# A change to a kernel

A Trainium2 kernel in Tile for eight cores. Each change is traced through the code before it is run; then its result is given, and at the end why.

## The inputs

From the reference program:

~~~python
kernel_name = 'mk_macaron_d1_jaxref_r8_d9d753'
~~~

The reference program's inputs, by name, type and shape, before any split over the cores:

~~~text
L0_attn_x: bfloat16 [32, 256, 128]
L0_attn_Wq: bfloat16 [128, 128]
L0_attn_Wk: bfloat16 [128, 128]
L0_attn_Wv: bfloat16 [128, 128]
L0_attn_Wo: bfloat16 [128, 128]
L0_attn_bo: bfloat16 [128]
L0_ffn_ln1_g: bfloat16 [128]
L0_ffn_ln1_b: bfloat16 [128]
L0_ffn_Wqkv: bfloat16 [128, 384]
L0_ffn_Wproj: bfloat16 [128, 128]
L0_ffn_ln2_g: bfloat16 [128]
L0_ffn_ln2_b: bfloat16 [128]
L0_ffn_Wgate: bfloat16 [128, 8]
L0_ffn_W1: bfloat16 [8, 128, 512]
L0_ffn_b1: bfloat16 [8, 512]
L0_ffn_W2: bfloat16 [8, 512, 128]
L0_ffn_b2: bfloat16 [8, 128]
~~~

## The kernel

This version passes the check below. Lines that stand in the diff are not repeated here, as marked.

~~~python
import math
import ml_dtypes
import numpy as np
import concourse.bass as bass
from concourse import mybir
from concourse.kernels.custom_comms.mesh import tile_mesh_allgather_device
dt = mybir.dt
AF = mybir.ActivationFunctionType
ALU = mybir.AluOpType
AX = mybir.AxisListType
F32, F16, BF16 = dt.float32, dt.float16, dt.bfloat16
GROUP = [list(range(8))]
EPS = 1e-5
CAPACITY = 2048.0
def input_shard_spec():
# ... lines 16 to 42 stand in the diff
    out = outs[0]
    PS = bass.MemoryType.PSUM
    cf_d = nc.inline_tensor(_f32_consts(), name="cf32")
    cb_d = nc.inline_tensor(_bf16_consts(), name="cbf16")
# ... lines 47 to 65 stand in the diff
            nc.sync.dma_start(out=xin[j][:], in_=xd[:, 4 * j : 4 * j + 4, :])
        rows = cp.tile([36, 128], BF16, name="rows")
        for i, k in enumerate(["L0_ffn_ln1_g", "L0_ffn_ln1_b", "L0_ffn_ln2_g", "L0_ffn_ln2_b"]):
            nc.sync.dma_start(out=rows[32 + i : 33 + i, :], in_=ins[k][:].rearrange("(o d) -> o d", o=1))
# ... lines 70 to 82 stand in the diff
        wg = cp.tile([128, 8], BF16, name="wg")
# ... lines 84 to 91 stand in the diff
        for i, k in enumerate(["L0_attn_Wq", "L0_attn_Wk", "L0_attn_Wv", "L0_attn_Wo"]):
            nc.sync.dma_start(out=wa[:, i, :], in_=ins[k][:, :])
        w1 = cp.tile([128, 8, 512], BF16, name="w1")
        w2 = cp.tile([128, 8, 4, 128], BF16, name="w2")
        def load_experts():
            for e in range(0, 8, 2):
                nc.sync.dma_start(
                    out=w1[:, e : e + 2, :], in_=ins["L0_ffn_W1"][e : e + 2, :, :].rearrange("e d f -> d e f")
                )
                nc.sync.dma_start(
                    out=w2[:, e : e + 2, :, :],
                    in_=ins["L0_ffn_W2"][e : e + 2, :, :].rearrange("e (c f) d -> f e c d", f=128),
# ... lines 104 to 138 stand in the diff
        V.tensor_copy(cols[:], prow[:])
# ... lines 140 to 153 stand in the diff
        order = mybir.DependencyInfo(mybir.DependencyClass.NoSync, mybir.DependencyReason.DATA)
        table = {"exp": None, "gelu": None}
        def act(kind, *args, **kw):
            ins_ = S.activation(*args, **kw)
            other = table["gelu" if kind == "exp" else "exp"]
            if other is not None:
                tc.add_manual_dep(ins_.ins, other.ins.name, order, reason="one activation table at a time")
            table[kind] = ins_
        def stats(src):
            st = mp.tile([128, 4, 6], F32, tag="bst", name="bst")
            mv = mp.tile([128, 4, 2], F32, tag="mv", name="mv")
            for t in range(4):
                V.bn_stats(st[:, t, :], src[:, t, :])
                V.bn_aggr(mv[:, t, :], st[:, t, :])
            ve = mp.tile([128, 4], F32, tag="ve", name="ve")
            V.tensor_scalar(out=ve[:], in0=mv[:, :, 1], scalar1=EPS, scalar2=None, op0=ALU.add)
            r = mp.tile([128, 4], F32, tag="r", name="r")
            G.tensor_tensor(out=r[:], in0=ve[:], in1=nhalf[:, 0:4], op=ALU.pow)
            return mv, r
        def normalize(dst, src, mv, r):
            for t in range(4):
                V.tensor_scalar(
                    out=dst[:, t, :], in0=src[:, t, :], scalar1=mv[:, t, 0:1], scalar2=r[:, t : t + 1],
                    op0=ALU.subtract, op1=ALU.mult,
                )
        def transposed(src, gcol, bcol, j):
            d16 = sp.tile([128, 512], F16, name=f"h16_{j}")
            dlo = sp.tile([128, 512], F16, name=f"hlo_{j}")
# ... lines 182 to 188 stand in the diff
                S.copy(d32[:], p[:])
            V.tensor_copy(d16[:], d32[:])
            G.tensor_tensor(out=dlo[:], in0=d32[:], in1=d16[:], op=ALU.subtract)
            return d16, dlo
# ... lines 193 to 362 stand in the diff
        bc = lambda a: a.rearrange("p (t o) -> p t o", o=1).to_broadcast([128, 4, 8])
        ew = expw.rearrange("p (o e) -> p o e", o=1).to_broadcast([128, 4, 8])
        def route(j, h16, hlo):
            pg = psm.tile([128, 4, 8], F32, tag="m", name="pg")
            for t in range(4):
                ts_ = slice(128 * t, 128 * t + 128)
                T.matmul(pg[:, t, :], h16[:, ts_], wg[:], start=True, stop=False)
                T.matmul(pg[:, t, :], hlo[:, ts_], wg[:], start=False, stop=True)
            lg = tl("lg")
            V.tensor_copy(lg[:], pg[:])
            mx1 = mp.tile([128, 4], F32, tag="mx1", name="mx1")
            V.tensor_reduce(out=mx1[:], in_=lg[:], axis=AX.X, op=ALU.max)
            ex = tl("ex")
            V.tensor_tensor(out=ex[:], in0=lg[:], in1=bc(mx1[:]), op=ALU.subtract)
            ee = tl("ee")
            act("exp", ee[:], ex[:], AF.Exp)
            sm = mp.tile([128, 4], F32, tag="sm", name="sm")
            V.tensor_reduce(out=sm[:], in_=ee[:], axis=AX.X, op=ALU.add)
            rs_ = mp.tile([128, 4], F32, tag="rs_", name="rs_")
            V.reciprocal(rs_[:], sm[:])
            def onehot(src, mxv, tag):
                w = tl(tag + "w")
                V.tensor_tensor(out=w[:], in0=src, in1=bc(mxv), op=ALU.is_equal)
                V.tensor_tensor(out=w[:], in0=w[:], in1=ew, op=ALU.mult)
                wm = mp.tile([128, 4], F32, tag=tag + "m", name=tag + "m")
                V.tensor_reduce(out=wm[:], in_=w[:], axis=AX.X, op=ALU.max)
                oh = tl(tag + "o")
                V.tensor_tensor(out=oh[:], in0=w[:], in1=bc(wm[:]), op=ALU.is_equal)
                return oh
            oh1 = onehot(lg[:], mx1[:], "o1")
            l2 = tl("l2")
            V.scalar_tensor_tensor(out=l2[:], in0=oh1[:], scalar=-3e38, in1=lg[:], op0=ALU.mult, op1=ALU.add)
            mx2 = mp.tile([128, 4], F32, tag="mx2", name="mx2")
            V.tensor_reduce(out=mx2[:], in_=l2[:], axis=AX.X, op=ALU.max)
            oh2 = onehot(l2[:], mx2[:], "o2")
            mkb = mp.tile([128, 4, 8], BF16, tag=f"mkb{j}", name="mkb")
            V.tensor_tensor(out=mkb[:], in0=oh1[:], in1=oh2[:], op=ALU.add)
            ge = mp.tile([128, 4, 8], F32, tag=f"ge{j}", name="ge")
            V.tensor_tensor(out=ge[:], in0=ee[:], in1=bc(rs_[:]), op=ALU.mult)
            V.tensor_tensor(out=ge[:], in0=ge[:], in1=mkb[:], op=ALU.mult)
            return ge, mkb
        def drop_over_capacity(ge, mkb):
            tot = psm.tile([128, 8], F32, tag="m", name="tot")
            for t in range(8):
                T.matmul(tot[:], oneb, mkb[t // 4][:, t % 4, :], start=t == 0, stop=t == 7)
            mine = mp.tile([128, 8], F32, tag="mine", name="mine")
            V.tensor_copy(mine[:], tot[:])
            every = mp.tile([128, 8, 8], F32, tag="every", name="every")
            tile_mesh_allgather_device(tc, every[:], mine[:], "R p f -> S p R f", replica_groups=GROUP)
            pcs = []
            for j in range(2):
                pc = psm.tile([128, 4, 8], F32, tag="m", name="pc")
                T.matmul(pc[:], trib, mkb[j][:], start=True, stop=False)
                for d in range(1, 4):
                    T.matmul(pc[:, d:4, :], oneb, mkb[j][:, 0 : 4 - d, :], start=False, stop=j == 0 and d == 3)
                if j:
                    for t in range(4):
                        T.matmul(
                            pc[:], oneb, mkb[0][:, t : t + 1, :].to_broadcast([128, 4, 8]), start=False, stop=t == 3
                        )
                cn = mp.tile([128, 4, 8], F32, tag=f"cn{j}", name="cn")
                V.tensor_copy(cn[:], pc[:])
                pcs.append(cn)
            wev = mp.tile([128, 8, 8], F32, tag="wev", name="wev")
            V.tensor_tensor(out=wev[:], in0=every[:], in1=rkm[:].rearrange("p (r e) -> p r e", r=8), op=ALU.mult)
            off = mp.tile([128, 8], F32, tag="off", name="off")
            V.tensor_reduce(out=off[:], in_=wev[:].rearrange("p r e -> p e r"), axis=AX.X, op=ALU.add)
            lim = mp.tile([128, 1, 8], F32, tag="lim", name="lim")
            V.tensor_scalar(out=lim[:, 0, :], in0=off[:], scalar1=-1.0, scalar2=CAPACITY, op0=ALU.mult, op1=ALU.add)
            for j in range(2):
                keep = tl("keep")
# ... lines 434 to 439 stand in the diff
                    ph = pst.tile([128, 512], F32, tag="st", name="ph")
                    T.matmul(ph[:], w1[:, e, 128 * c : 128 * c + 128], h16[:], start=True, stop=True)
# ... lines 442 to 450 stand in the diff
                        op0=ALU.mult, op1=ALU.add,
                    )
        def ffn(finish):
            xn = [sp.tile([128, 4, 128], F32, name=f"xn{j}") for j in range(2)]
            ge, mkb, h2 = {}, {}, {}
            def prep(j):
                mv, r1 = stats(x[j])
                r2 = mp.tile([128, 4], F32, tag="r2", name="r2")
                V.tensor_tensor(out=r2[:], in0=r1[:], in1=r1[:], op=ALU.mult)
                V.tensor_tensor(out=r2[:], in0=r2[:], in1=mv[:, :, 1], op=ALU.mult)
                V.tensor_scalar(out=r2[:], in0=r2[:], scalar1=EPS, scalar2=None, op0=ALU.add)
                r3 = mp.tile([128, 4], F32, tag="r3", name="r3")
                G.tensor_tensor(out=r3[:], in0=r2[:], in1=nhalf[:, 0:4], op=ALU.pow)
                r12 = mp.tile([128, 4], F32, tag="r12", name="r12")
                V.tensor_tensor(out=r12[:], in0=r1[:], in1=r3[:], op=ALU.mult)
                xh = wp.tile([128, 4, 128], F32, tag="xh", name="xh")
                normalize(xh, x[j], mv, r12)
                h = transposed(xh, g1c, be1c, j)
                normalize(xn[j], x[j], mv, r1)
                return h
            def emit(b, py):
                j, bb = divmod(b, 2)
                xs = xn[j][:, 2 * bb : 2 * bb + 2, :]
                V.tensor_tensor(out=xs, in0=xs, in1=py[:], op=ALU.add)
                if bb == 1:
                    mv2, rr = stats(xn[j])
                    xh = wp.tile([128, 4, 128], F32, tag="xh", name="xh")
                    normalize(xh, xn[j], mv2, rr)
                    h2[j] = transposed(xh, g2c, be2c, j)
                    ge[j], mkb[j] = route(j, *h2[j])
            attention(prep, True, wproj[:], None, emit)
            drop_over_capacity(ge, mkb)
            for j in range(2):
                experts(j, h2[j][0], xn[j], ge[j])
                finish(j, xn[j])
        def finish_first(j, xn):
            V.scalar_tensor_tensor(out=x[j][:], in0=xn[:], scalar=0.5, in1=x[j][:], op0=ALU.mult, op1=ALU.add)
        load_experts()
        ffn(finish_first)
        def prep_mid(j):
            mv, r1 = stats(x[j])
            xh = wp.tile([128, 4, 128], F32, tag="xh", name="xh")
            normalize(xh, x[j], mv, r1)
            return transposed(xh, None, None, j)
        def emit_mid(b, py):
            j, bb = divmod(b, 2)
            xs = x[j][:, 2 * bb : 2 * bb + 2, :]
            V.tensor_tensor(out=xs, in0=xs, in1=py[:], op=ALU.add)
        attention(prep_mid, False, wa[:, 3, :], bo[0:1, :], emit_mid)
        od = out[:, :, :].rearrange("(r b) (q p) d -> p r (b q) d", r=8, p=128)
        def finish_last(j, xn):
            xo = sp.tile([128, 512], BF16, name=f"xo{j}")
# ... lines 503 to 510 stand in the diff
                    out=od[:, r, 4 * j : 4 * j + 4, :], in_=gat[:, r, :].rearrange("p (t d) -> p t d", t=4)
                )
        ffn(finish_last)
~~~

## The check

Each version is built for the chip and then run in the instruction-level simulator with its race detector on. The run must end, and the outputs must be finite and agree with the reference within bounds. A version can fail by a data race, a semaphore race, a deadlock, NaN or inf, wrong values, a read of memory that it has not written, or a refusal by the build. The simulator fills memory that was never written with NaN and refuses most reads of bytes that still belong to an earlier tile. Tile gives a tile its slot at its first write; tiles of one tag take their slots in the order in which the code first writes them, while other ready work may be reordered; a deadlock over slots is found when the kernel is built. The race detector takes semaphore waits and drains, with what follows from them, as order. Queue order serves between TensorE's matmuls and transposes, except in the row-tile case below; on another engine it does not order a compute instruction's write after an earlier compute instruction's read, whatever the distance. It also counts as data races, when nothing orders them, two engines on one PSUM bank and 32-partition quadrant, reads included; two matmuls from different row tiles of one tiling mode into one bank and quadrant; and two Pool instructions in which different Q7 cores both read or both write the same 16 partitions, the cores being counted from each operand's start partition. A wait on an engine's compute instruction covers its earlier compute instructions. Most reads of SBUF or PSUM bytes last written under another tensor's name are refused, padding included.

## Change 1, to the kernel above

~~~diff
--- before.py
+++ after.py
@@ -16,27 +16,32 @@
     return {"L0_attn_x": (("core_a", "core_b", "hbm"), None, None)}
 def _f32_consts():
     p = np.arange(128)
-    i = p % 8
-    f = i % 4
+    f = (p % 64) // 8 % 4
     inv = (1.0 / 10000.0 ** (np.arange(0, 8, 2, dtype=np.float32) / np.float32(8.0))).astype(np.float32)
     ang = np.arange(256, dtype=np.float32)[None, :] * inv[f][:, None]
     cos, sin = np.cos(ang), np.sin(ang)
     sc = np.float32(1.0 / math.sqrt(8.0))
     ident = np.eye(128, dtype=np.float32)
-    rowmask = ((p[:, None] % 32) // 8 == np.arange(4)[None, :]).astype(np.float32)
     expw = np.tile(8.0 - np.arange(8, dtype=np.float32), (128, 1))
-    return np.concatenate([cos * sc, sin * sc, cos, sin, ident, rowmask, expw], axis=1).astype(np.float32)
+    return np.concatenate([cos * sc, sin * sc, cos, sin, ident, expw], axis=1).astype(np.float32)
 def _bf16_consts():
     p = np.arange(128)
     ident = np.eye(128)
-    diag = np.where(p[None, :] <= p[:, None], 0.0, -1e30)
     tri = (p[:, None] <= p[None, :]).astype(np.float64)
     ones = np.ones((128, 128))
-    return np.concatenate([ident, np.tile(diag, (1, 4)), tri, ones, np.tile(diag.T, (1, 4))], axis=1).astype(ml_dtypes.bfloat16)
-def _ksel():
-    return (
-        np.eye(32, 4, dtype=np.float16)[:, None, :, None] * np.ones((1, 1, 1, 512), dtype=np.float16)
-    )
+    return np.concatenate([ident, tri, ones], axis=1).astype(ml_dtypes.bfloat16)
+BIG = 60000.0
+def _f16_consts():
+    sel = np.zeros((128, 4, 2, 64))
+    for hp in range(2):
+        sel[48 + hp, :, hp, :] = 1.0
+    r = np.arange(64)
+    sel[64:, :, :] = BIG * np.eye(64)[:, None, None, :]
+    tq = np.zeros((128, 64))
+    tk = np.zeros((128, 64))
+    tq[64:] = -BIG * (r[None, :] < r[:, None])
+    tk[64:] = -BIG * (r[None, :] > r[:, None])
+    return np.concatenate([sel.reshape(128, 512), tq, tk], axis=1).astype(np.float16)
 def kernel(tc, ins, outs):
     nc = tc.nc
     V, S, G, T = nc.vector, nc.scalar, nc.gpsimd, nc.tensor
@@ -47,19 +52,22 @@
     rk_d = nc.inline_tensor(
         np.repeat((np.arange(8)[None, :] < np.arange(8)[:, None]).astype(np.float32), 8, axis=1), name="rkmask"
     )
-    ks_d = nc.inline_tensor(_ksel(), name="kselc")
+    ch_d = nc.inline_tensor(_f16_consts(), name="cf16")
     with (
         tc.tile_pool(name="const", bufs=1) as cp,
         tc.tile_pool(name="state", bufs=1) as sp,
         tc.tile_pool(name="work", bufs=2) as wp,
-        tc.tile_pool(name="small", bufs=3) as mp,
-        tc.tile_pool(name="pp", bufs=4) as pp,
+        tc.tile_pool(name="work1", bufs=1) as w1p,
+        tc.tile_pool(name="small", bufs=2) as mp,
         tc.tile_pool(name="psm", bufs=2, space=PS) as psm,
         tc.tile_pool(name="pst", bufs=3, space=PS) as pst,
-        tc.tile_pool(name="psx", bufs=3, space=PS) as psx,
+        tc.tile_pool(name="psx", bufs=2, space=PS) as psx,
+        tc.tile_pool(name="pso", bufs=1, space=PS) as pso,
     ):
-        cb = cp.tile([128, 128 * 11], BF16, name="cb")
+        cb = cp.tile([128, 128 * 3], BF16, name="cb")
         nc.scalar.dma_start(out=cb[:], in_=cb_d[:, :])
+        ch = cp.tile([128, 640], F16, name="ch")
+        nc.scalar.dma_start(out=ch[:], in_=ch_d[:, :])
         xin = [cp.tile([128, 4, 128], BF16, name=f"xin{j}") for j in range(2)]
         xd = ins["L0_attn_x"][:, :, :].rearrange("b (q p) d -> p (b q) d", p=128)
         for j in range(2):
@@ -70,13 +78,13 @@
         nc.sync.dma_start(out=rows[0:32, :], in_=ins["L0_ffn_b1"][:, :].rearrange("e (c f) -> (e c) f", f=128))
         wqkv = cp.tile([128, 384], BF16, name="wqkv")
         nc.scalar.dma_start(out=wqkv[:], in_=ins["L0_ffn_Wqkv"][:, :])
-        cf = cp.tile([128, 1024 + 128 + 4 + 8], F32, name="cf")
+        cf = cp.tile([128, 1024 + 128 + 8], F32, name="cf")
         nc.scalar.dma_start(out=cf[:, 1024:], in_=cf_d[:, 1024:])
         nc.scalar.dma_start(out=cf[:, 0:1024], in_=cf_d[:, 0:1024])
-        qst = [cp.tile([128, 4, 512], F16, name=f"qst{j}") for j in range(2)]
-        kst = [cp.tile([128, 4, 4, 512], F16, name=f"kst{j}") for j in range(2)]
-        for j in range(2):
-            nc.sync.dma_start(out=kst[j][96:128, :, :, :], in_=ks_d[:, :, :, :].to_broadcast([32, 4, 4, 512]))
+        qd = [cp.tile([128, 2, 8, 512], F16, name=f"qd{j}") for j in range(2)]
+        kz = [cp.tile([128, 8, 8, 2, 64], F16, name=f"kz{j}") for j in range(2)]
+        kd = [cp.tile([128, 2, 8, 512], F16, name="kd")] * 2
+        qz = [cp.tile([128, 8, 8, 2, 64], F16, name="qz")] * 2
         wa = cp.tile([128, 4, 128], BF16, name="wa")
         wproj = cp.tile([128, 128], BF16, name="wproj")
         nc.sync.dma_start(out=wproj[:], in_=ins["L0_ffn_Wproj"][:, :])
@@ -84,8 +92,10 @@
         nc.sync.dma_start(out=wg[:], in_=ins["L0_ffn_Wgate"][:, :])
         bo = cp.tile([1, 128], BF16, name="bo")
         nc.sync.dma_start(out=bo[:], in_=ins["L0_attn_bo"][:].rearrange("(o d) -> o d", o=1))
-        b2 = cp.tile([1, 8 * 128], BF16, name="b2")
-        nc.sync.dma_start(out=b2[:], in_=ins["L0_ffn_b2"][:, :].rearrange("e d -> (e d)").rearrange("(o d) -> o d", o=1))
+        b2 = cp.tile([32, 4, 128], BF16, name="b2")
+        G.memset(b2[:], 0.0)
+        for t in range(4):
+            nc.sync.dma_start(out=b2[8 * t : 8 * t + 8, t, :], in_=ins["L0_ffn_b2"][:, :])
         pid = nc.sync.partition_id()
         rkm = cp.tile([128, 64], F32, name="rkm")
         nc.sync.dma_start(out=rkm[:], in_=rk_d[bass.ds(pid, 1), :].to_broadcast([128, 64]))
@@ -104,35 +114,37 @@
                 )
         cosq, sinq, cosk, sink = (cf[:, 256 * i : 256 * (i + 1)] for i in range(4))
         id32 = cf[:, 1024:1152]
-        rowmask = cf[:, 1152:1156]
-        expw = cf[:, 1156:1164]
+        expw = cf[:, 1152:1160]
         idb = cb[:, 0:128]
-        mask4 = cb[:, 128:640]
-        trib = cb[:, 640:768]
-        oneb = cb[:, 768:896]
-        maskT4 = cb[:, 896:1408]
+        trib = cb[:, 128:256]
+        oneb = cb[:, 256:384]
         for i in range(24):
-            warm = psx.tile([128, 512], F32, tag="mx", name="warm")
-            T.matmul(warm[:], idb, mask4, start=True, stop=True)
+            warm = psx.tile([128, 384], F32, tag="mx", name="warm")
+            T.matmul(warm[:], idb, cb[:], start=True, stop=True)
+        zsel = ch[:, 0:512].rearrange("p (o c) -> p o c", o=1).to_broadcast([128, 16, 512])
         for j in range(2):
-            z = kst[j][0:96, :, :, :].rearrange("p a b t -> p (a b t)").bitcast(F32)
-            if j == 0:
-                V.memset(z[:, 0:2560], 0.0)
-                G.memset(z[:, 2560:4096], 0.0)
-            else:
-                G.memset(z, 0.0)
-            G.memset(qst[j][96:128, :, :].rearrange("p a t -> p (a t)").bitcast(F32), 0.0)
+            e_ = V if j == 0 else G
+            for d, c0 in ((kd[j], 576), (qd[j], 512))[j:]:
+                m = ch[:, c0 : c0 + 64].rearrange("p (o c) -> p o c", o=1).to_broadcast([128, 64, 64])
+                e_.tensor_copy(d[:, 0, :, :].rearrange("p a (b t) -> p (a b) t", t=64), m)
+                e_.memset(d[:, 1, :, :].rearrange("p a t -> p (a t)").bitcast(F32), 0.0)
+            for d in (qz[j], kz[j])[j:]:
+                dd = d[:].rearrange("p a b h t -> p (a b h t)").rearrange("p (u c) -> p u c", c=512)
+                (V.tensor_copy if j == 0 else S.copy)(dd, zsel)
         id16 = cp.tile([128, 128], F16, name="id16")
         V.tensor_copy(id16[:], idb)
         nhalf = cp.tile([128, 8], F32, name="nhalf")
         V.memset(nhalf[:], -0.5)
-        nm16 = [cp.tile([128, 2, 4, 32], F16, name=f"nm16_{i}") for i in range(2)]
-        for t_ in nm16:
-            V.memset(t_[:], 0.0)
-        scr = [nc.dram_tensor(f"scr{i}", [4, 128, 512], F16) for i in range(6)]
-        vaug = [cp.tile([128, 4, 16, 9], F16, name=f"vaug{j}") for j in range(2)]
+        scr = [nc.dram_tensor(f"scr{i}", [2, 2, 3, 8, 8, 512], F16) for i in range(6)]
+        mscr = [nc.dram_tensor(f"mscr{i}", [2, 8, 4, 64], F16) for i in range(12)]
+        vz = [cp.tile([128, 2, 4, 8, 18], F16, name=f"vz{j}") for j in range(2)]
         for j in range(2):
-            V.memset(vaug[j][:], 1.0)
+            G.memset(vz[j][:].rearrange("p a b c d -> p (a b c d)").bitcast(F32), 0.0)
+            for hp in range(2):
+                G.memset(vz[j][64 * hp : 64 * hp + 64, :, :, :, 9 * hp + 8 : 9 * hp + 9], 1.0)
+        prob = [cp.tile([128, 6 * 512], F16, name=f"prob{i}") for i in range(3)]
+        for t_ in prob:
+            G.memset(t_[:, 2048:3072].bitcast(F32), 0.0)
         prow = psm.tile([128, 36], BF16, tag="m", name="prow")
         T.transpose(prow[:], rows[:], idb[0:36, 0:36])
         cols = cp.tile([128, 36], F32, name="cols")
@@ -140,14 +152,25 @@
         b1c = cols[:, 0:32].rearrange("p (e c) -> p e c", e=8)
         g1c, be1c, g2c, be2c = (cols[:, 32 + i : 33 + i] for i in range(4))
         wv4 = wqkv[:].rearrange("p (h s i) -> p h s i", s=3, i=8)
+        perm = lambda a: a.rearrange("p (h i c) -> p h i c", h=2, i=8)
         wqr = cp.tile([128, 4, 128], BF16, name="wqr")
         wvf = cp.tile([128, 128], BF16, name="wvf")
+        wap = cp.tile([128, 2, 128], BF16, name="wap")
         V.tensor_copy(wvf[:].rearrange("p (h i) -> p h i", i=8), wv4[:, :, 2, :])
+        wv5 = wqkv[:].rearrange("p (c h s i) -> p s h i c", h=2, s=3, i=8)
         for j in range(2):
-            V.tensor_copy(wqr[:, 2 * j, :].rearrange("p (h i) -> p h i", i=8), wv4[:, :, j, :])
-            r = wqr[:, 2 * j + 1, :].rearrange("p (h i) -> p h i", i=8)
-            V.tensor_scalar(out=r[:, :, 0:4], in0=wv4[:, :, j, 4:8], scalar1=-1.0, scalar2=None, op0=ALU.mult)
-            V.tensor_copy(r[:, :, 4:8], wv4[:, :, j, 0:4])
+            r = perm(wqr[:, 2 * j + 1, :])
+            for hp in range(2):
+                V.tensor_copy(perm(wqr[:, 2 * j, :])[:, hp, :, :], wv5[:, j, hp, :, :])
+                V.tensor_scalar(
+                    out=r[:, hp, 0:4, :], in0=wv5[:, j, hp, 4:8, :], scalar1=-1.0, scalar2=None, op0=ALU.mult
+                )
+                V.tensor_copy(r[:, hp, 4:8, :], wv5[:, j, hp, 0:4, :])
+        for j in range(2):
+            for hp in range(2):
+                G.tensor_copy(
+                    perm(wap[:, j, :])[:, hp, :, :], wa[:, j, :].rearrange("p (c h i) -> p h i c", h=2, i=8)[:, hp, :, :]
+                )
         x = [sp.tile([128, 4, 128], F32, name=f"x{j}") for j in range(2)]
         for j in range(2):
             V.tensor_copy(x[j][:], xin[j][:])
@@ -182,7 +205,7 @@
             p = psm.tile([128, 512], F32, tag="m", name="ptr")
             for t in range(4):
                 T.transpose(p[:, 128 * t : 128 * t + 128], src[:, t, :], id32)
-            d32 = wp.tile([128, 512], F32, tag="d32", name="d32")
+            d32 = w1p.tile([128, 512], F32, tag="d32", name="d32")
             if gcol is not None:
                 S.activation(d32[:], p[:], AF.Identity, bias=bcol, scale=gcol)
             else:
@@ -193,170 +216,237 @@
         layer = [0]
         SC = 1.0 / math.sqrt(8.0)
         def project(j, h16, hlo, rope):
-            hl = wp.tile([128, 4, 512], F16, tag="hl", name="hl")
-            for w in range(2):
+            hl = wp.tile([128, 6, 512], F16, tag="hl", name="hl")
+            sd = scr[2 * layer[0] + j]
+            for w in (1, 0):
                 p = psm.tile([128, 512], F32, tag="m", name="pq")
-                wt = wqr[:, 2 * w, :] if rope else wa[:, w, :]
+                wt = wqr[:, 2 * w, :] if rope else wap[:, w, :]
                 T.matmul(p[:], wt, h16[:], start=True, stop=False)
                 T.matmul(p[:], wt, hlo[:], start=False, stop=True)
-                hi = hl[:, 2 * w, :]
+                hi = hl[:, 3 * w, :]
+                lo = hl[:, 4 if w else 2, :]
                 if rope:
                     cs = (cosq, cosk)[w].rearrange("p (o s) -> p o s", o=1).to_broadcast([128, 2, 256])
                     sn = (sinq, sink)[w].rearrange("p (o s) -> p o s", o=1).to_broadcast([128, 2, 256])
                     p2 = psm.tile([128, 512], F32, tag="m", name="pr")
                     T.matmul(p2[:], wqr[:, 2 * w + 1, :], h16[:], start=True, stop=False)
                     T.matmul(p2[:], wqr[:, 2 * w + 1, :], hlo[:], start=False, stop=True)
-                    t1 = wp.tile([128, 512], F32, tag="t1", name="t1")
-                    t2 = wp.tile([128, 512], F32, tag="t2", name="t2")
-                    t3 = wp.tile([128, 512], F32, tag="t3", name="t3")
+                    yield
+                    t1 = w1p.tile([128, 512], F32, tag="t1", name="t1")
+                    t2 = w1p.tile([128, 512], F32, tag="t2", name="t2")
+                    t3 = w1p.tile([128, 512], F32, tag="t3", name="t3")
                     r3 = lambda a: a.rearrange("p (b s) -> p b s", s=256)
                     V.tensor_tensor(out=r3(t1[:]), in0=r3(p[:]), in1=cs, op=ALU.mult)
                     V.tensor_tensor(out=r3(t2[:]), in0=r3(p2[:]), in1=sn, op=ALU.mult)
                     G.tensor_tensor(out=t3[:], in0=t1[:], in1=t2[:], op=ALU.add)
                     V.tensor_copy(hi, t3[:])
-                    G.tensor_tensor(out=hl[:, 2 * w + 1, :], in0=t3[:], in1=hi, op=ALU.subtract)
+                    G.tensor_tensor(out=lo, in0=t3[:], in1=hi, op=ALU.subtract)
                 else:
+                    yield
                     S.mul(hi, p[:], SC if w == 0 else 1.0)
                     V.scalar_tensor_tensor(
-                        out=hl[:, 2 * w + 1, :], in0=p[:], scalar=SC if w == 0 else 1.0, in1=hi,
-                        op0=ALU.mult, op1=ALU.subtract,
+                        out=lo, in0=p[:], scalar=SC if w == 0 else 1.0, in1=hi, op0=ALU.mult, op1=ALU.subtract,
                     )
-            sd = scr[2 * layer[0] + j]
-            nc.sync.dma_start(out=sd[:, :, :].rearrange("w p t -> p w t"), in_=hl[:])
-            for part, w in enumerate((0, 0, 1)):
+                V.tensor_copy(hl[:, 5 if w else 1, :], hi)
+                for hp in range(2):
+                    nc.sync.dma_start(
+                        out=sd[w, hp, :, :, :, :].rearrange("s i c t -> (i c) s t"),
+                        in_=hl[64 * hp : 64 * hp + 64, 3 * w : 3 * w + 3, :],
+                    )
+                zd, dd = (kz[j], kd[j]) if w else (qz[j], qd[j])
+                srow = lambda hp, n, w=w: sd[w, hp, :, :, :, :].rearrange("s i c t -> (s i) c t")[0:n]
+                for hp in range(2):
+                    if w:
+                        fn = lambda hp=hp, dd=dd, srow=srow: nc.sync.dma_start(
+                            out=dd[8 * hp : 8 * hp + 8, :, :, :].rearrange("p c a t -> p c (a t)"),
+                            in_=srow(hp, 8).rearrange("p c t -> p (c t)").rearrange("p (o f) -> p o f", o=1).to_broadcast([8, 2, 4096]),
+                        )
+                    else:
+                        fn = lambda hp=hp, zd=zd, srow=srow: nc.sync.dma_start(
+                            out=zd[8 * hp : 8 * hp + 8, :, :, hp, :],
+                            in_=srow(hp, 8).rearrange("p c (b t) -> p c b t", b=8),
+                        )
+                    if j == 0:
+                        fn()
+                    else:
+                        loads.append(fn)
+                yield
+            nc.sync.dma_start(
+                out=qd[j][0:48, :, :, :].rearrange("p c a t -> p c (a t)"),
+                in_=sd[0, :, :, :, :, :].rearrange("h s i c t -> (h s i) (c t)").rearrange("p (o f) -> p o f", o=1).to_broadcast([48, 2, 4096]),
+            )
+            for hp in range(2):
                 nc.sync.dma_start(
-                    out=qst[j][32 * part : 32 * part + 32, :, :], in_=sd[w, :, :].rearrange("(g p) t -> p g t", g=4)
-                )
-            for v in range(4):
-                for part, w in enumerate((2, 3, 2)):
+                    out=kz[j][24 * hp : 24 * hp + 24, :, :, hp, :],
+                    in_=sd[1, hp, :, :, :, :].rearrange("s i c (b t) -> (s i) c b t", b=8),
+                )
+            hdup = w1p.tile([128, 8, 2, 64], F16, tag="hdup", name="hdup")
+            G.tensor_copy(hdup[:], h16[:].rearrange("p (b o k) -> p b o k", b=8, o=1).to_broadcast([128, 8, 2, 64]))
+            for bb in range(2):
+                pv = psm.tile([128, 4, 128], F32, tag="m", name="pv")
+                for kb in range(4):
+                    T.matmul(pv[:, kb, :], hdup[:, 4 * bb + kb, :, :].rearrange("p o k -> p (o k)"), wvf[:] if rope else wa[:, 2, :], start=kb == 0, stop=kb == 3)
+                for hp in range(2):
+                    ps = slice(64 * hp, 64 * hp + 64)
+                    S.copy(
+                        vz[j][ps, bb, :, :, 9 * hp : 9 * hp + 8],
+                        pv[ps, :, :].rearrange("p k (c h i) -> p k c h i", h=2, i=8)[:, :, :, hp, :],
+                    )
+                yield
+        clock, pending = [0], []
+        def later(n, fn):
+            pending.append((clock[0] + n, len(pending), fn))
+        def tick(all_=False):
+            while True:
+                clock[0] += 1
+                due = [e_ for e_ in pending if e_[0] <= clock[0]]
+                for e_ in due:
+                    pending.remove(e_)
+                for e_ in due:
+                    e_[2]()
+                if not (all_ and pending):
+                    break
+        raws, loads = {}, []
+        def max_bank(b, n):
+            j, bb = divmod(b, 2)
+            gg, p = divmod(n, 5)
+            if n == 0:
+                raws[b] = mp.tile([128, 2, 5, 8], F32, tag="raw", name="raw")
+            raw = raws[b]
+            mx = psx.tile([128, 512], F32, tag="mx", name="mx")
+            jobs = [(p, 3, 0), (p, 2, 256), (p, 0, 448)] if p < 4 else [(c, 1, 128 * c) for c in range(4)]
+            for x_, (c, i, o) in enumerate(jobs):
+                c += 4 * gg
+                lw = qz[j][:, c, 4 * bb + i, :, :].rearrange("p h t -> p (h t)")
+                if i:
+                    T.matmul(
+                        mx[:, o : o + 64 * i], lw, kd[j][:, 1, c, 256 * bb : 256 * bb + 64 * i], start=x_ == 0, stop=False
+                    )
+                t0 = 256 * bb + 64 * i
+                T.matmul(
+                    mx[:, o + 64 * i : o + 64 * i + 64], lw, kd[j][:, 0, c, t0 : t0 + 64],
+                    start=False, stop=x_ == len(jobs) - 1,
+                )
+            V.tensor_reduce(
+                out=raw[:, gg, p, :], in_=mx[:].rearrange("p (s k) -> p s k", k=64), axis=AX.X, op=ALU.max, negate=True
+            )
+            if n == 9:
+                nm = mp.tile([128, 2, 4, 4], F16, tag="nm", name="nm")
+                G.tensor_copy(nm[:, :, :, 0], raw[:, :, 0:4, 7])
+                V.tensor_reduce(out=nm[:, :, :, 3], in_=raw[:, :, 0:4, 0:4], axis=AX.X, op=ALU.min)
+                V.tensor_reduce(out=nm[:, :, :, 2], in_=raw[:, :, 0:4, 4:7], axis=AX.X, op=ALU.min)
+                V.tensor_reduce(
+                    out=nm[:, :, :, 1], in_=raw[:, :, 4, :].rearrange("p g (c s) -> p g c s", s=2), axis=AX.X, op=ALU.min
+                )
+                ms = mscr[4 * layer[0] + b]
+                def turn():
+                    pn = psm.tile([32, 128], F16, tag="m", name="pn")
+                    T.transpose(pn[:], nm[:].rearrange("p g c i -> p (g c i)"), id16[:])
+                    nmT = mp.tile([32, 128], F16, tag="nmT", name="nmT")
+                    S.copy(nmT[:], pn[:])
                     nc.sync.dma_start(
-                        out=kst[j][32 * part + 8 * v : 32 * part + 8 * v + 8, :, v, :],
-                        in_=sd[w, :, :].rearrange("(g v i) t -> v i g t", g=4, v=4)[v, :, :, :],
+                        out=ms[:, :, :, :].rearrange("h c i q -> (c i) h q"), in_=nmT[:].rearrange("p (h q) -> p h q", h=2)
                     )
-            q16 = sp.tile([128, 512], F16, name=f"q16_{j}")
-            km16 = sp.tile([128, 4, 4, 128], F16, name=f"km16_{j}")
-            V.tensor_copy(q16[:], hl[:, 0, :])
-            for v in range(4):
-                V.tensor_scalar(
-                    out=km16[:, :, v, :], in0=hl[:, 2, :].rearrange("p (t k) -> p t k", k=128),
-                    scalar1=rowmask[:, v : v + 1], scalar2=None, op0=ALU.mult,
-                )
-            pv = psm.tile([128, 512], F32, tag="m", name="pv")
-            for t in range(4):
+                    for cpy in range(2):
+                        nc.sync.dma_start(
+                            out=qd[j][48:50, cpy, :, 256 * bb : 256 * bb + 256],
+                            in_=ms[:, :, :, :].rearrange("h c i q -> h c (i q)"),
+                        )
+                later(1, turn)
+        def score_bank(b, gg, p, pr):
+            j, bb = divmod(b, 2)
+            st = pst.tile([128, 512], F32, tag="st", name="st")
+            if p < 4:
+                jobs = [(p, 0, 0, 1, 0), (p, 0, 1, 3, 64), (p, 1, 2, 2, 256), (p, 2, 2, 1, 384), (p, 2, 3, 1, 448)]
+            else:
+                jobs = [(c, kb, kb, 1, 128 * c + 32 * (kb - 1)) for c in range(4) for kb in (1, 3)]
+            for x_, (c, kb, qb, n, o) in enumerate(jobs):
+                c += 4 * gg
+                t0 = 256 * bb + 64 * qb
                 T.matmul(
-                    pv[:, 128 * t : 128 * t + 128], h16[:, 128 * t : 128 * t + 128], wvf[:] if rope else wa[:, 2, :],
-                    start=True, stop=True,
-                )
-            S.copy(vaug[j][:, :, :, 0:8], pv[:].rearrange("p (t h i) -> p t h i", t=4, i=8))
-            return q16, km16
-        raws = {}
-        def max_unit(qk, b, i):
-            q16, km16 = qk[b // 2]
-            bb = b % 2
-            slot, g = divmod(i, 4)
-            qb, kb = ((0, 0), (1, 0), (1, 1))[slot]
-            if i == 0:
-                raws[b] = mp.tile([128, 3, 16], F32, tag="raw", name="raw")
-            raw = raws[b]
-            mx = psx.tile([128, 4, 128], F32, tag="mx", name="mx")
-            rs = slice(32 * g, 32 * g + 32)
-            T.matmul(
-                mx[:], q16[rs, 256 * bb + 128 * qb : 256 * bb + 128 * qb + 128],
-                km16[rs, 2 * bb + kb, :, :], start=True, stop=qb != kb, tile_position=(32 * g, 0),
-            )
-            if qb == kb:
-                m4 = mask4.rearrange("p (v k) -> p v k", v=4)
-                for c in range(4):
-                    ps = slice(32 * c, 32 * c + 32)
-                    T.matmul(
-                        mx[ps, :, 32 * c : 128], idb[ps, ps], m4[ps, :, 32 * c : 128],
-                        start=False, stop=True, tile_position=(32 * c, 32 * c),
-                    )
-            V.tensor_reduce(out=raw[:, slot, 4 * g : 4 * g + 4], in_=mx[:], axis=AX.X, op=ALU.max, negate=True)
-            if i == 11:
-                nm = nm16[b % 2]
-                r4 = lambda a: a.rearrange("p (g v) -> p g v", v=4)
-                V.tensor_copy(nm[:, 0, :, 0:4], r4(raw[:, 0, :]))
-                V.tensor_tensor(out=nm[:, 1, :, 0:4], in0=r4(raw[:, 1, :]), in1=r4(raw[:, 2, :]), op=ALU.min)
-                pn = psm.tile([128, 256], F16, tag="m", name="pn")
-                for q_ in range(2):
-                    T.transpose(pn[:, 128 * q_ : 128 * q_ + 128], nm[:, q_, :, :].rearrange("p g v -> p (g v)"), id16[:])
-                nmT = wp.tile([128, 256], F16, tag="nmT", name="nmT")
-                S.copy(nmT[:], pn[:])
-                for g_ in range(4):
-                    G.tensor_copy(
-                        qst[b // 2][96:128, g_, 256 * bb : 256 * bb + 256], nmT[32 * g_ : 32 * g_ + 32, :]
-                    )
-        def mask_T(dst, heads):
-            m4 = maskT4.rearrange("p (v q) -> p v q", v=4)
-            for c in range(4):
-                ps = slice(32 * c, 32 * c + 32)
+                    st[:, o : o + 64 * n], kz[j][:, c, 4 * bb + kb, :, :].rearrange("p h t -> p (h t)"),
+                    qd[j][:, 0 if kb == qb else 1, c, t0 : t0 + 64 * n], start=x_ == 0, stop=x_ == len(jobs) - 1,
+                )
+            if p < 4:
+                act("exp", pr[:, 512 * p : 512 * p + 512], st[:], AF.Exp)
+            else:
+                zp = pr[:, 2048:3072].rearrange("p (s z q) -> p s z q", z=2, q=64)
+                act("exp", zp[:, :, 1, :], st[:].rearrange("p (s q) -> p s q", q=64), AF.Exp)
+        def pv_pair(b, gg, p, pr, po):
+            j, bb = divmod(b, 2)
+            c = 4 * gg + p
+            o, z = 512 * p, 2048 + 256 * p
+            first = c == 0
+            for qt, kb, o_ in (
+                (0, 0, o), (0, 1, z), (1, 0, o + 128), (1, 1, o + 256), (1, 2, o + 384), (1, 3, z + 128),
+            ):
                 T.matmul(
-                    dst[ps, :, 0 : 32 * c + 32], idb[ps, ps], m4[ps, 0:heads, 0 : 32 * c + 32],
-                    start=False, stop=True, tile_position=(32 * c, 32 * c),
-                )
-        def score_units(b, wo, bias, emit):
-            j, bb = divmod(b, 2)
-            po = psm.tile([128, 2, 16, 9], F32, tag="m", name="po")
-            for g in range(4):
-                p0s = []
-                for vp in range(2):
-                    st0 = pst.tile([128, 2, 256], F32, tag="st", name="st0")
-                    for vi in range(2):
+                    po[:, qt, c, :], pr[:, o_ : o_ + 128], vz[j][:, bb, kb, c, :], start=first, stop=c == 7 and kb == 3,
+                )
+                first = False
+        def weigh(b, po, wo, bias, emit):
+            po4 = po[:].rearrange("p a c (h i) -> p a (c h) i", h=2)
+            rl = mp.tile([128, 2, 16, 1], F32, tag="rl", name="rl")
+            V.reciprocal(rl[:], po4[:, :, :, 8:9])
+            on = wp.tile([128, 2, 16, 8], F16, tag="on", name="on")
+            V.tensor_tensor(out=on[:], in0=po4[:, :, :, 0:8], in1=rl[:].to_broadcast([128, 2, 16, 8]), op=ALU.mult)
+            def turn():
+                pt = psm.tile([128, 256], F16, tag="m", name="pt")
+                for qb in range(2):
+                    T.transpose(pt[:, 128 * qb : 128 * qb + 128], on[:, qb, :, :].rearrange("p h i -> p (h i)"), id16[:])
+                oT = wp.tile([128, 256], F16, tag="oT", name="oT")
+                S.copy(oT[:], pt[:])
+                def out_():
+                    py = psm.tile([128, 2, 128], F32, tag="m", name="py")
+                    for qb in range(2):
+                        T.matmul(py[:, qb, :], oT[:, 128 * qb : 128 * qb + 128], wo, start=qb == 0, stop=qb == 1 and bias is None)
+                    if bias is not None:
                         T.matmul(
-                            st0[:, vi, :], kst[j][:, g, 2 * vp + vi, 256 * bb : 256 * bb + 128],
-                            qst[j][:, g, 256 * bb : 256 * bb + 256], start=vi == 0, stop=False,
+                            py[:], oneb[0:1, :], bias.rearrange("p (o d) -> p o d", o=1).to_broadcast([1, 2, 128]),
+                            start=False, stop=True,
                         )
-                    mask_T(st0, 2)
-                    p0 = pp.tile([128, 2, 256], F16, tag="p0", name="p0")
-                    act("exp", p0[:], st0[:], AF.Exp)
-                    p0s.append(p0)
-                    yield
-                st1 = pst.tile([128, 4, 128], F32, tag="st", name="st1")
-                for v in range(4):
-                    T.matmul(
-                        st1[:, v, :], kst[j][:, g, v, 256 * bb + 128 : 256 * bb + 256],
-                        qst[j][:, g, 256 * bb + 128 : 256 * bb + 256], start=v == 0, stop=False,
-                    )
-                mask_T(st1, 4)
-                p1 = pp.tile([128, 4, 128], F16, tag="p1", name="p1")
-                act("exp", p1[:], st1[:], AF.Exp)
-                yield
-                for v in range(4):
-                    h = 4 * g + v
-                    p0 = p0s[v // 2]
-                    T.matmul(po[:, 0, h, :], p0[:, v % 2, 0:128], vaug[j][:, 2 * bb, h, :], start=True, stop=True)
-                    T.matmul(po[:, 1, h, :], p0[:, v % 2, 128:256], vaug[j][:, 2 * bb, h, :], start=True, stop=False)
-                    T.matmul(po[:, 1, h, :], p1[:, v, :], vaug[j][:, 2 * bb + 1, h, :], start=False, stop=True)
-            rl = mp.tile([128, 2, 16, 1], F32, tag="rl", name="rl")
-            V.reciprocal(rl[:], po[:, :, :, 8:9])
-            on = wp.tile([128, 2, 16, 8], F16, tag="on", name="on")
-            V.tensor_tensor(out=on[:], in0=po[:, :, :, 0:8], in1=rl[:].to_broadcast([128, 2, 16, 8]), op=ALU.mult)
-            pt = psm.tile([128, 256], F16, tag="m", name="pt")
-            for qb in range(2):
-                T.transpose(pt[:, 128 * qb : 128 * qb + 128], on[:, qb, :, :].rearrange("p h i -> p (h i)"), id16[:])
-            oT = wp.tile([128, 256], F16, tag="oT", name="oT")
-            S.copy(oT[:], pt[:])
-            py = psm.tile([128, 2, 128], F32, tag="m", name="py")
-            for qb in range(2):
-                T.matmul(py[:, qb, :], oT[:, 128 * qb : 128 * qb + 128], wo, start=True, stop=bias is None)
-                if bias is not None:
-                    T.matmul(py[:, qb, :], oneb[0:1, :], bias, start=False, stop=True)
-            emit(b, py)
+                    emit(b, py)
+                later(2, out_)
+            later(2, turn)
+        def front(prep, j, rope):
+            h = prep(j)
+            yield
+            yield from project(j, *h, rope)
         def attention(prep, rope, wo, bias, emit):
-            qk = {}
-            h = prep(0)
-            qk[0] = project(0, *h, rope)
-            for i in range(12):
-                max_unit(qk, 0, i)
-            h = prep(1)
-            qk[1] = project(1, *h, rope)
-            for b in range(4):
-                i = 0
-                for _ in score_units(b, wo, bias, emit):
-                    if b < 3:
-                        max_unit(qk, b + 1, i)
-                        i += 1
+            for _ in front(prep, 0, rope):
+                pass
+            bg = front(prep, 1, rope)
+            for n in range(10):
+                max_bank(0, n)
+                tick()
+                next(bg, None)
+            prev = None
+            po = None
+            for u in range(9):
+                b, gg = divmod(u, 2)
+                if u < 8:
+                    pr = prob[u % 3]
+                for p in range(5):
+                    if u < 8:
+                        score_bank(b, gg, p, pr)
+                        s_ = 5 * gg + p
+                        for n in ([s_], ([], [], [], [0, 1], [2, 3], [4, 5], [6], [7], [8], [9])[s_], [s_], [])[b]:
+                            max_bank(b + 1, n)
+                        if b == 0 and s_ == 9:
+                            for fn in loads:
+                                fn()
+                            loads.clear()
+                    if prev is not None and p < 4:
+                        pb, pg, ppr = prev
+                        if pg == 0 and p == 0:
+                            po = pso.tile([128, 2, 8, 18], F32, tag="po", name="po")
+                        pv_pair(pb, pg, p, ppr, po)
+                        if pg == 1 and p == 3:
+                            weigh(pb, po, wo, bias, emit)
+                    tick()
+                    next(bg, None)
+                prev = (b, gg, pr)
+            tick(True)
             layer[0] += 1
         def tl(tag, dtype=F32):
             return mp.tile([128, 4, 8], dtype, tag=tag, name=tag)
@@ -434,6 +524,13 @@
                 V.tensor_tensor(out=keep[:], in0=pcs[j][:], in1=lim[:].to_broadcast([128, 4, 8]), op=ALU.is_le)
                 V.tensor_tensor(out=ge[j][:], in0=ge[j][:], in1=keep[:], op=ALU.mult)
         def experts(j, h16, xn, ge):
+            pgt = psm.tile([32, 128], F32, tag="m", name="pgt")
+            T.transpose(pgt[:], ge[:].rearrange("p t e -> p (t e)"), id32)
+            geT = mp.tile([32, 128], F16, tag="geT", name="geT")
+            V.tensor_copy(geT[:], pgt[:])
+            pb2 = psm.tile([128, 4, 128], F32, tag="m", name="pb2")
+            T.matmul(pb2[:], geT[:], b2[:], start=True, stop=True)
+            V.tensor_tensor(out=xn[:], in0=xn[:], in1=pb2[:], op=ALU.add)
             for e in range(8):
                 hm = wp.tile([128, 4, 512], F16, tag="hm", name="hm")
                 for c in range(4):
@@ -442,9 +539,11 @@
                     act("gelu", hm[:, c, :], ph[:], AF.Gelu, bias=b1c[:, e, c : c + 1])
                 pe = psx.tile([128, 4, 128], F32, tag="mx", name="pe")
                 for t in range(4):
-                    T.matmul(pe[:, t, :], oneb[0:1, :], b2[0:1, 128 * e : 128 * e + 128], start=True, stop=False)
                     for c in range(4):
-                        T.matmul(pe[:, t, :], hm[:, c, 128 * t : 128 * t + 128], w2[:, e, c, :], start=False, stop=c == 3)
+                        T.matmul(
+                            pe[:, t, :], hm[:, c, 128 * t : 128 * t + 128], w2[:, e, c, :],
+                            start=t == 0 and c == 0, stop=t == 3 and c == 3,
+                        )
                 for t in range(4):
                     V.scalar_tensor_tensor(
                         out=xn[:, t, :], in0=pe[:, t, :], scalar=ge[:, t, e : e + 1], in1=xn[:, t, :],
@@ -503,8 +602,8 @@
             V.scalar_tensor_tensor(
                 out=xo[:].rearrange("p (t d) -> p t d", t=4), in0=xn[:], scalar=0.5, in1=x[j][:], op0=ALU.mult, op1=ALU.add
             )
-            gat = sp.tile([128, 8, 512], BF16, name=f"gat{j}")
-            tile_mesh_allgather_device(tc, gat[:], xo[:], "R p f -> S p R f", replica_groups=GROUP)
+            gat = (kd[0][:, 1, :, :] if j else qz[0][:, 0:4, :, :, :].rearrange("p c b h t -> p (c b h t)").rearrange("p (r f) -> p r f", r=8)).bitcast(BF16)
+            tile_mesh_allgather_device(tc, gat, xo[:], "R p f -> S p R f", replica_groups=GROUP)
             for r in range(8):
                 eng = nc.sync if r % 2 == 0 else nc.scalar
                 eng.dma_start(
~~~

### Trace

1. Hunks in order.
 - Constants: `cf` is 1160 columns wide, `cb` 384, and a new `ch` is [128,640] F16.
 - Pools: `small` 3→2, new `work1` (1); PSUM `psm` 2, `pst` 3, `psx` 2, `pso` 1.
 - `qst`/`kst` become `qd`, `kz` (per j) and `kd`, `qz` (one tile each, listed twice).
 - `b2` becomes [32,4,128]; new `vz`, three `prob`, `wap`, twelve `mscr`, reshaped `scr`.
 - `d32` and t1–t3 move to `w1p`.
 - `project`, `max_bank`, `score_bank`, `pv_pair`, `weigh` and `attention` are rewritten around generators and delayed closures.
 - `experts` adds the bias by one matmul; `gat` becomes a view of `qz`/`kd`.

2. PSUM space. 2+3+2+1 = 8 banks. `po` is 2·8·18·4 = 1152 B; `mx`, `st`, `pv` are 2048 B each. It fits exactly.

3. SBUF bytes per partition.
 - Const: cb 768, ch 1280, xin 2048, rows 256, wqkv 768, cf 4640; qd 32768, kz 32768, kd 16384, qz 16384; wa 1024, wproj 256, wg 32, bo 256, b2 1024, rkm 256, w1 8192, w2 8192, id16 256, nhalf 32, vz 4608, prob 18432, cols 160, wqr 1024, wvf 256, wap 512. Sum 152576.
 - State: x 4096, h16/hlo 4096, xn 4096, xo 2048 = 14336.
 - Work ×2: hl 6144, xh 2048, on 512, oT 512, hm 4096 = 26624.
 - Work1: 2048·5 = 10240.
 - Small, one set: LayerNorm scalars and bst about 288, raw 320, nm 64, nmT 256, rl 128, routing tiles about 1728, gather and capacity tiles about 864, geT 256; about 3904, twice 7808.
 - Total about 211584 against about 208 KiB. It fits with about 1.2 KiB; the aliased `gat` (which would cost 16 KiB) explains the design. Anything allocated inside the gather helper is not printed.

4. Initialisation. `sel` sets rows 48/49 to 1 and rows 64–127 to 60000·eye, which F16 holds exactly. For j=0 the loops cover kd, qd, qz, kz; for j=1 `[j:]` leaves qd and kz, the first two being shared. `zsel` is 16·512 = 8192 elements, equal to 8·8·2·64. Copy 1 of `qd`/`kd` is zeroed. All 128 rows are written before any matmul, so no NaN source is left, rows 50–63 included.

5. Pool cores. `G.memset(vz[j]...)` covers 128 partitions; then `G.memset(vz[j][64 * hp : ...])` starts at 64, so counted from the start partition core 0 writes 64–79, which core 4 wrote. Is that ordered? The two overlap in bytes, a WAW that Tile records; the Trainium skill's GPSIMD page says program order alone is not enough between cores. Tile generates the semaphores for recorded dependencies, but the printed lines do not show this wait. It stays a risk. The `prob` memsets touch other bytes, yet start at partition 0, so the same question arises for them against the memsets at 64.

6. Projection layout. Column order (h i c) gives partition 64h+8i+c; `sd[w, hp]` as `(i c) s t` is [64,3,512], matching the source. `f=(p%64)//8%4` is i%4, right for rope. Slots are q: hi,hi,lo and k: hi,lo,hi, so 24 rows per head give hi·hi+hi·lo+lo·hi. `kz[24*hp...]` fills only half hp, so cross-head products vanish. `qd` takes 48 rows, both copies.

7. Shared kd/qz. Could j=1 overwrite them while blocks 0 and 1 need them? For j=1 the loads are appended to `loads` and run at b==0, s_==9, after `max_bank(1, 9)`. `max_bank(2, 0)` first comes at b=1, s_=3. The generator yields 1+4+2=7 times and is advanced 10 times before the main loop, so the list is full by then. In the next layer j=0 loads follow `max_bank(3, 9)`; Tile records the WAR.

8. max_bank. p=0: i=3 gives columns 0–191 and 192–255; i=2 gives 256–383 and 384–447; i=0 gives 448–511. Only the first matmul has start; the PSUM page says later ones overwrite where bits are clear. p=4: c=0..3, 128 columns each. All 512 are written. Raw entries 0:4, 4:7, 7 and row 4 match nm indices 3, 2, 0, 1. `tk` masks key>query on the diagonal. `V.tensor_reduce` into F16 `nm` uses min, which accumulates nothing, yet a builder check on it cannot be excluded.

9. Shift rows. nm transposes to 32 rows (c i) by (h q); `ms` h c i q returns as qd[48:50]. The turn is due one tick later: for block 0 within the opening loop, for block 1 after s_=9 of b=0, for 2 and 3 likewise. Every one precedes its `score_bank` in program order.

10. score_bank, pv_pair. p<4 fills 0–64, 64–256, 256–384, 384–448, 448–512. Bank 4 puts kb 1 and 3 at 128c and 128c+64; the exp writes z=1 halves, the zero halves staying from the memset. pv_pair reads o (q0,q1 of kb0), z (zero,q1 of kb1), o+128, o+256, o+384, z+128 (zero,q3 of kb3). Causality is complete. `po` starts once at c=0 and later columns overwrite. vz columns 9hp..9hp+8 hold v and one; `rl` divides by index 8.

11. Slots of tag "m". p and p2 stay live across a yield, while pn, pt or py may follow in write order. Does their release need one of those? t1 and t2 read p and p2 and wait only on w1p slots and cs/sn; no cycle. One-slot `hdup` is freed by pv matmuls; one-slot `po` is read in `weigh` before the next block's first pv_pair. With `small` at 2, each tag has at most two live tiles: prep and emit run whole, and the code is done with one block's `raw` before it writes the next.

12. Experts. geT row (t e) against b2 row 8t+e, column t: sum of ge·b2 per token, after the capacity cut. F16 with BF16 operands already occurs in `route`. pe: start only at t=0,c=0, other columns overwrite. Right.

13. gat alias. qz[0][:,0:4] and kd[0][:,1] are 4096 elements, [8,512], same tensors, so names agree. Can a peer write too early? A peer reaches finish_last only after the capacity gather received this core's `mine`, which follows all four blocks and thus every qz/kd read. Rows are all overwritten before the output DMA.

14. DRAM. scr index ≤5, mscr ≤11 over three attentions; no reuse. Writes precede reads on tracked tensors.

15. Weighing. No certain fault appears. The riskiest accesses are the Pool memset at partition 64 over a just-cleared vz, closed by Tile's recorded WAW, and the tight SBUF sum, closed by step 3. The forecast is a pass.

Verdict before the run: it passes the check (chance of passing: 69 in 100).

### Result

The version passed the check.

## Why change 1 passed

A near version produced NaN or inf:

~~~text
concourse.bass_interp.WorkerFailure: Worker process crashed during simulation: 1 (exit code 1), 2 (exit code 1), 3 (exit code 1), 4 (exit code 1), 5 (exit code 1), 6 (exit code 1), 7 (exit code 1), 8 (exit code 1)
Worker 1 raised bass_rust.NonfiniteError: the PE array's copy of I-663's weights has 3 nonfinite elements, 0.018310546875%
(The other workers' errors are in this exception's `raised`, and on stderr.)
~~~

From that version to this one:

~~~diff
--- before.py
+++ after.py
@@ -254,18 +254,21 @@
                         in_=hl[64 * hp : 64 * hp + 64, 3 * w : 3 * w + 3, :],
                     )
-                zd, dd, n = (kz[j], kd[j], 24) if w else (qz[j], qd[j], 8)
-                srow = lambda hp, n: sd[w, hp, :, :, :, :].rearrange("s i c t -> (s i) c t")[0:n]
-                if w:
-                    for hp in range(2):
-                        nc.sync.dma_start(
+                zd, dd = (kz[j], kd[j]) if w else (qz[j], qd[j])
+                srow = lambda hp, n, w=w: sd[w, hp, :, :, :, :].rearrange("s i c t -> (s i) c t")[0:n]
+                for hp in range(2):
+                    if w:
+                        fn = lambda hp=hp, dd=dd, srow=srow: nc.sync.dma_start(
                             out=dd[8 * hp : 8 * hp + 8, :, :, :].rearrange("p c a t -> p c (a t)"),
                             in_=srow(hp, 8).rearrange("p c t -> p (c t)").rearrange("p (o f) -> p o f", o=1).to_broadcast([8, 2, 4096]),
                         )
-                else:
-                    for hp in range(2):
-                        nc.sync.dma_start(
+                    else:
+                        fn = lambda hp=hp, zd=zd, srow=srow: nc.sync.dma_start(
                             out=zd[8 * hp : 8 * hp + 8, :, :, hp, :],
                             in_=srow(hp, 8).rearrange("p c (b t) -> p c b t", b=8),
                         )
+                    if j == 0:
+                        fn()
+                    else:
+                        loads.append(fn)
                 yield
             nc.sync.dma_start(
@@ -304,5 +307,5 @@
                 if not (all_ and pending):
                     break
-        raws = {}
+        raws, loads = {}, []
         def max_bank(b, n):
             j, bb = divmod(b, 2)
@@ -427,6 +430,11 @@
                     if u < 8:
                         score_bank(b, gg, p, pr)
-                        if b < 3:
-                            max_bank(b + 1, 5 * gg + p)
+                        s_ = 5 * gg + p
+                        for n in ([s_], ([], [], [], [0, 1], [2, 3], [4, 5], [6], [7], [8], [9])[s_], [s_], [])[b]:
+                            max_bank(b + 1, n)
+                        if b == 0 and s_ == 9:
+                            for fn in loads:
+                                fn()
+                            loads.clear()
                     if prev is not None and p < 4:
                         pb, pg, ppr = prev
~~~

`kd` and `qz` are each one tile listed twice (`[...] * 2`), so block 1's maxima must be read before the second half's keys and queries land. The passing code queues those loads (`loads.append(fn)`) and runs them at `if b == 0 and s_ == 9:`, after `max_bank(1, 9)`. `max_bank(2, 0)` first comes at b=1, s_=3. The defaults `hp=hp`, `dd=dd` or `zd=zd`, `srow=srow` and `w=w` keep each queued DMA's own source and target.

The near version issued them inside `project`: the `kd` load on the advance after `max_bank(0, 2)`, the `qz` load on the one after `max_bank(0, 4)`. Tile kept that program order, so no race was reported. The rest of block 0 and all of block 1 took maxima from the second half's keys, and later its queries.

A shift that is too small lets `exp` pass what F16 holds in `pr`, which `pv_pair` feeds as weights. The message fits: 3 of 128·128 = 16384 is 0.0183%. That I-663 is such a matmul is likely; the message does not name the tile. The rule comes from the code: deferral must outlast the shared tile's last reader.

On a chip. No chip run of this version is shown, and a pass in the simulator leaves that open.

The trace in hindsight. The forecast was right. Step 7 decided it: it asked about the shared `kd`/`qz` and closed it with the line the near version lacks; its counts (7 yields, 10 advances, s_=3) hold. Step 4 is false in "the first two being shared": in its order these are `kd` and `qd`, but the shared tiles are `kd` and `qz`. Step 11's "pn, pt or py may follow" does not arise while `p` and `p2` wait across a yield: the second half's generator is spent at n=7 of the opening loop, and the first `turn`, block 0's, runs at n=9. The byte sum (211584 against about 208 KiB) and the bank sum (8) recount correctly. Step 15 ranked the `vz` memset and space as riskiest, while the shared tiles were where a near version broke. The pass settles step 5's Pool order, step 8's F16 `min` check and step 11's slots in build and simulator. Steps 3 and 13 leaned on an unprinted gather helper; step 5 on a wait not printed.

To carry over. When a change lets two halves share one tile and interleaves their work, list the tile's last read for the first half and first write for the second in program order: Tile preserves that order, so a write placed too early gives wrong data without a race.
